# A change to a kernel

A Trainium2 kernel in raw Bass for eight cores. Each change is traced through the code before it is run; then its result is given, and at the end why.

## The inputs

From the reference program:

~~~python
kernel_name = 'mk_vit_tower_d1_tok_img256_r4_15c676'
~~~

The reference program's inputs, by name, type and shape, before any split over the cores:

~~~text
x: float32 [32, 64, 64, 64]
L0_tok_ln_q_w: float32 [64]
L0_tok_ln_q_b: float32 [64]
L0_tok_Wq: float32 [64, 64]
L0_tok_ln_kv_w: float32 [64]
L0_tok_ln_kv_b: float32 [64]
L0_tok_Wkv: float32 [128, 64]
L0_tok_proj_w: float32 [64, 64]
L0_tok_proj_b: float32 [64]
L0_attn_f_in_proj_w: float32 [256, 64]
L0_attn_f_in_proj_b: float32 [256]
L0_attn_f_x_proj_w: float32 [384, 128]
L0_attn_f_x_proj_b: float32 [384]
L0_attn_f_dt_bias: float32 [128]
L0_attn_f_A_log: float32 [128, 16]
L0_attn_f_D_skip: float32 [128]
L0_attn_f_out_proj_w: float32 [64, 128]
L0_attn_f_out_proj_b: float32 [64]
L0_attn_b_in_proj_w: float32 [256, 64]
L0_attn_b_in_proj_b: float32 [256]
L0_attn_b_x_proj_w: float32 [384, 128]
L0_attn_b_x_proj_b: float32 [384]
L0_attn_b_dt_bias: float32 [128]
L0_attn_b_A_log: float32 [128, 16]
L0_attn_b_D_skip: float32 [128]
L0_attn_b_out_proj_w: float32 [64, 128]
L0_attn_b_out_proj_b: float32 [64]
L0_attn_norm_w: float32 [64]
L0_attn_norm_b: float32 [64]
L0_attn_conv_w: float32 [64, 1, 3]
L0_attn_conv_b: float32 [64]
L0_ffn_gate_w: float32 [64, 16]
L0_ffn_gate_b: float32 [16]
L0_ffn_w1: float32 [16, 64, 128]
L0_ffn_w2: float32 [16, 64, 128]
L0_ffn_w3: float32 [16, 128, 64]
~~~

## The kernel

This version passes the check below. Parts that the changes do not touch are left out, as marked.

~~~python
from contextlib import contextmanager
import concourse.bass as bass
from concourse import mybir
F32 = mybir.dt.float32
F16 = mybir.dt.float16
BF16 = mybir.dt.bfloat16
ALU = mybir.AluOpType
ACT = mybir.ActivationFunctionType
AX = mybir.AxisListType
CORES = 8
BATCH, C, SIDE, STRIDE, HEADS = 32 // CORES, 64, 64, 4, 8
T = (SIDE // STRIDE) ** 2
N = STRIDE * STRIDE
PIX = N * T
HALVES = 2
STEPS = BATCH // HALVES
COLS = STEPS * T
DI, SN = 128, 16
SP = DI // HEADS
EXPERTS, HID = 16, 128
EPS = 1e-5
BANK = 512
CH = 2 * BANK
# ... lines 24 to 58 stand in the diff
         ("lnq_w", 1), ("lnq_b", 1), ("lnkv_w", 1), ("lnkv_b", 1), ("proj_b", 1)]
for _d in "fb":
    PARTS += [(_d + "_win", 512), (_d + "_wx", 384), (_d + "_wo", 128 if _d == "f" else 64), (_d + "_alog", 16), (_d + "_bxi", 1),
              (_d + "_bz", 1), (_d + "_bdt", 1), (_d + "_dtb", 1), (_d + "_bB", 1), (_d + "_bC", 1),
              (_d + "_skip", 128), (_d + "_bo", 1)]
PARTS += [("norm_w", 1), ("norm_b", 1), ("conv_w", 3), ("conv_b", 1), ("gate", 32), ("gate_b", 16), ("rank", 16)]
# ... lines 65 to 70 left out
class Core:
    def __init__(self, nc):
# ... lines 73 to 78 left out
        self.rsel = nc.alloc_sbuf_tensor("rsel", [96, 4 * 128], BF16)
# ... lines 80 to 82 left out
        self.cols = nc.alloc_sbuf_tensor("cols", [128, 16], F32)
        self.neg_a = nc.alloc_sbuf_tensor("neg_a", [128, 2 * SP], F32)
        self.h = nc.alloc_sbuf_tensor("h", [128, COLS], F32)
        self.x = nc.alloc_sbuf_tensor("x_norm", [128, COLS], F32)
        self.wo_centred = nc.alloc_sbuf_tensor("wo_centred", [128, C], F32)
        self.w_raw = nc.alloc_sbuf_tensor("w_raw", [128, 2 * EXPERTS * HID], F32)
# ... lines 89 to 91 left out
        self.arena = nc.alloc_sbuf_tensor("arena", [128, self.arena_words], F32)
        self.psum = nc.alloc_psum_tensor("psum", [128, 8 * BANK], F32)
        self.used = 0
    def p(self, name, i=0, w=None):
        at, width = AT[name]
# ... lines 97 to 102 left out
    def stage(self):
        self.used, self.sems = 0, {}
        yield
        self.nc.all_engine_barrier()
        self.nc.clear_and_free_semaphores(list(self.sems.values()))
        self.nc.all_engine_barrier()
    def take(self, words, dtype=F32):
        at, self.used = self.used, self.used + words
        assert self.used <= self.arena_words, self.used
        view = self.arena[:, at:at + words]
        return view if dtype == F32 else view.bitcast(dtype)
    def bank(self, b, n=1):
        return self.psum[:, b * BANK:(b + n) * BANK]
def attention_and_tower(core, xin, params, bsel, rsel, weights, out):
    nc, p, S = core.nc, core.p, core.sem
# ... lines 118 to 132 left out
    rows = core.bank(4, 2)
# ... lines 134 to 136 left out
    core.used = 0
# ... lines 138 to 154 left out
    with nc.Block() as block:
        @block.sync
        def _(sp):
            def load_pixels(s):
                for c in range(KCH):
                    sp.dma_start(xt[s][:, chunk(c)], xin[s][:, chunk(c)]).then_inc(S(f"x_in{s}_{c}"), 16)
            load_pixels(0)
            sp.dma_start(core.pack[:, 0:EARLY], params[:, 0:EARLY]).then_inc(S("params_in"), 16)
            load_pixels(1)
            sp.dma_start(core.pack[:, EARLY:], params[:, EARLY:]).then_inc(S("late_params_in"), 16)
            sp.dma_start(core.bsel[:, :], bsel).then_inc(S("late_params_in"), 16)
            sp.dma_start(core.rsel[:, :], rsel).then_inc(S("late_params_in"), 16)
            for kept, source in zip((core.w_raw, core.sel, core.w3), weights):
                sp.dma_start(kept[:, :], source).then_inc(core.weights_in, 16)
            tower_sync(sp, core, t, tower_sem, out)
        @block.gpsimd
        def _(pool):
            def mean(s, par):
                for c in range(KCH):
                    pool.wait_ge(S(f"x_in{s}_{c}"), 16)
                pool.wait_ge(S("rf_sum"), s)
                x = xt[par]
                pool.tensor_tensor(mean_t, x[:, 0:8 * T], x[:, 8 * T:16 * T], ALU.add).then_inc(S("mean_part"), 1)
# ... lines 178 to 184 left out
                pool.tensor_tensor(rf, mean_t[:, 0:T], mean_t[:, T:2 * T], ALU.add).then_inc(S("rf_sum"), 1)
            def step(s, par, front, back, pre):
                if pre:
                    mean(s + 1, 1 - par)
                if front:
                    pool.wait_ge(S("s_exp"), s + 1)
                    pool.tensor_tensor(gain, prob, rstd[par], ALU.mult).then_inc(S("gain"), 1)
                    pool.wait_ge(S("gain"), s + 1)
                    pool.wait_ge(S("inv_den"), s + 1)
                    pool.tensor_tensor(by_n(prob), by_n(gain), bcast_n(rden, N), ALU.mult).then_inc(S("prob"), 1)
                if s == STEPS:
                    for c in range(2):
                        pool.wait_ge(S("av"), KCH * (s - 1) + c + 1)
                        early = by_n(v[1 - par])[:, :, c * TQ:(c + 1) * TQ]
                        pool.tensor_tensor(early[:, 0:8], early[:, 0:8], early[:, 8:16], ALU.add).then_inc(S("av_half"), 1)
# ... lines 200 to 202 left out
        def _(act):
            def pre_x(s, c):
                if s > 0 and c == 0:
                    act.wait_ge(S("sum_x2"), s)
                act.wait_ge(S(f"x_in{s}_{c}"), 16)
                act.activation(xsq[:, chunk(c)], xt[s][:, chunk(c)], ACT.Square).then_inc(S("x_sq"), 1)
            def pre_rf(s):
                act.wait_ge(S("rf_sum"), s + 1)
                act.activation(rf_sq, rf, ACT.Square, scale=1.0 / N).then_inc(S("rf_sq"), 1)
# ... lines 212 to 215 left out
            def pre_q_square(s):
                act.wait_ge(S("q_stats"), s + 1)
                act.activation(q_musq, small[:, 0:T], ACT.Square, scale=1.0 / N).then_inc(S("q_musq"), 1)
            def pre_q_rstd(s):
# ... lines 220 to 222 left out
                act.activation(q_rstd, q_rstd, ACT.Exp, scale=-0.5).then_inc(S("q_rstd"), 1)
            def pre_x_square(s):
# ... lines 225 to 227 left out
                act.activation(musq, rows, ACT.Square).then_inc(S("x_musq"), 1)
            def pre_x_rstd(s, par):
# ... lines 230 to 232 left out
                act.activation(rstd[par], rstd[par], ACT.Exp, scale=-0.5).then_inc(S("x_rstd"), 1)
            def v_out(s, par, c):
                act.wait_ge(S("v_mm"), KCH * s + c + 1)
                act.activation(v[par][:, c * CH:(c + 1) * CH], v_slot(s, c), ACT.Copy).then_inc(S("v_out"), 1)
            def step(s, par, front, back, pre):
# ... lines 238 to 253 left out
                if front:
                    act.wait_ge(S("s_centred"), s + 1)
                    act.activation(prob, prob, ACT.Exp).then_inc(S("s_exp"), 1)
# ... lines 257 to 264 left out
                if front:
                    act.wait_ge(S("prob"), s + 1)
                    act.activation(hi, prob, ACT.Copy).then_inc(S("prob_hi"), 1)
# ... lines 268 to 280 left out
            act.activation(core.neg_a[:, SP:2 * SP], p("b_alog"), ACT.Exp).then_inc(S("a_exp"), 1)
# ... lines 282 to 284 left out
        def _(dve):
            def mean_first():
                dve.wait_ge(S("x_in0_0"), 16)
                for c in range(1, KCH):
# ... lines 289 to 291 left out
                    dve.tensor_tensor(mean_t[:, 0:CH], xt[0][:, chunk(0)] if c == 1 else mean_t[:, 0:CH],
                                      xt[0][:, chunk(c)], ALU.add).then_inc(S("mean_first"), 1)
# ... lines 294 to 297 left out
                dve.tensor_tensor(rf, mean_t[:, 0:T], mean_t[:, T:2 * T], ALU.add).then_inc(S("rf_sum"), 1)
            def scale_weights():
# ... lines 300 to 302 left out
                dve.tensor_scalar(scaled[:, 256:384], p("wv"), p("lnkv_w"), None, ALU.mult).then_inc(S("fold_scaled"), 1)
            def fold():
# ... lines 305 to 309 left out
                dve.tensor_scalar(core.cols[:, 0:1], fold_cols[:, 0:1], C ** -0.5, None, ALU.mult).then_inc(S("folded"), 1)
            def fold_out_bias():
                dve.wait_ge(S("bias_o_mm"), 1)
                dve.tensor_tensor(core.cols[:, 2:3], fold_cols[:, 2:3], p("proj_b"), ALU.add).then_inc(S("bias_o"), 1)
            def fold_late():
# ... lines 315 to 324 left out
                dve.tensor_scalar(core.neg_a[:, :], core.neg_a[:, :], -1.0, None, ALU.mult).then_inc(S("folded"), 1)
            def pre_q_var(s):
                dve.wait_ge(S("q_musq"), s + 1)
                dve.tensor_tensor(q_rstd, small[:, T:2 * T], q_musq, ALU.subtract).then_inc(S("q_var"), 1)
            def pre_q(s):
                dve.wait_ge(S("q_rstd"), s + 1)
                dve.wait_ge(S("q_mm"), s + 1)
                dve.tensor_tensor(q, qb[:, 0:T], q_rstd, ALU.mult).then_inc(S("q_scaled"), 1)
                dve.wait_ge(S("q_scaled"), s + 1)
                dve.wait_ge(S("folded"), 1)
                dve.tensor_scalar(q, q, q_bias, None, ALU.add).then_inc(S("q_out"), 1)
            def pre_x(s, par):
                dve.wait_ge(S("sum_x2"), s + 1)
                dve.wait_ge(S("x_musq"), s + 1)
                dve.tensor_tensor(rstd[par], rows, musq, ALU.subtract).then_inc(S("x_var"), 1)
# ... lines 340 to 348 left out
            def split_prob(s):
# ... lines 350 to 352 left out
                dve.scalar_tensor_tensor(prob16, hi, p("dup"), prob, ALU.mult, ALU.add).then_inc(S("prob16"), 1)
            def weigh_v(s, par, c):
# ... lines 355 to 358 left out
                dve.tensor_tensor(quarter, by_n(prob_slot(s, c)), quarter, ALU.mult).then_inc(S("av"), 1)
# ... lines 360 to 366 left out
            def halve_last(s, w):
                dve.wait_ge(S("av"), KCH * (s + 1))
                late = by_n(w)[:, :, T // 2:T]
                dve.tensor_tensor(late[:, 0:8], late[:, 0:8], late[:, 8:16], ALU.add).then_inc(S("av_part"), 1)
                dve.wait_ge(S("av_half"), 2)
            def finish(s):
                dve.wait_ge(S("o_mm"), s + 1)
                dve.wait_ge(S("h_base"), s + 1)
                cols = core.h[:, bass.ds(s * T, T)]
                dve.tensor_tensor(cols, qb[:, T:2 * T], cols, ALU.add).then_inc(S("h_out"), 1)
            def step(s, par, front, back, pre):
# ... lines 378 to 395 left out
                if front:
# ... lines 397 to 400 left out
                    dve.tensor_tensor(prob, rows, rstd[par], ALU.mult).then_inc(S("s_scaled"), 1)
# ... lines 402 to 441 left out
        def _(pe):
            def quarters(weights, source):
                for half in range(2):
                    for g in range(4):
                        view = by_n(source)[:, half * 8:half * 8 + 8, g * TQ:(g + 1) * TQ]
# ... lines 447 to 456 left out
            def fold_out_bias():
                pe.wait_ge(S("folded"), 1)
                pe.matmul(fold_cols[:, 2:3], p("proj"), core.cols[:, 1:2], start=True, stop=True).then_inc(S("bias_o_mm"), 1)
# ... lines 460 to 477 left out
            def pre_sum(s, par):
                for c in range(KCH):
                    pe.wait_ge(S(f"x_in{s}_{c}"), 16)
# ... lines 481 to 576 left out
            schedule(step)
            tower_rest()
class Tower:
    def __init__(self, core):
        take = core.take
        self.w_high, self.w_low = (take(EXPERTS * HID, F16) for _ in range(2))
# ... lines 583 to 601 stand in the diff
        self.top, self.pick, self.second_top, self.ratio, self.weight = (take(PICKS) for _ in range(5))
        self.dispatch_parts = take(PICKS * EXPERTS, F16)
# ... lines 604 to 611 stand in the diff
        self.z_bank = [self.y_bank[1]] + [self.high_bank] * 3
        self.b_bank = [self.y_bank[0]] + [self.high_bank] * 3
        self.h1_bank = [core.bank(b) for b in (0, 1)]
        self.h2_bank = [core.bank(b) for b in (2, 3)]
        self.d_bank = [core.bank(b) for b in (6, 7)]
    def norm_banks(self, i):
        if i in (0, 1, 5):
            bank = {0: self.y_bank[0], 1: self.high_bank, 5: self.y_bank[1]}[i]
            return bank[:, 0:T], bank[:, T:2 * T]
        return self.low_bank[:, 0:T], self.high_bank[:, 0:T]
    def out_bank(self, r):
        return self.y_bank[1] if r == 3 else self.low_bank
    def route_banks(self, j):
        bank = self.y_bank[j]
# ... lines 626 to 631 stand in the diff
    p, x, h = core.p, core.x[:, :], core.h[:, :]
    def centre(i):
        j = i % 2
        if i < 2:
            pe.wait_ge(core.sem("h_out"), j + 1)
        if i >= 4:
            pe.wait_ge(S("h_out"), j + 1)
        pe.matmul(t.norm_banks(i)[0], p("center"), half(h, j), start=True, stop=True).then_inc(S("centred"), 1)
    def variance(i):
        pe.wait_ge(S("squares"), i + 1)
        if i in (2, 3, 4):
            pe.wait_ge(S("b_out"), min(i, 4))
        pe.matmul(t.norm_banks(i)[1], p("mean"), t.square[i % 2], start=True, stop=True).then_inc(S("variance"), 1)
    def project_in(r, name):
        d, j = RUNS[r]
        pe.wait_ge(S("x_ready"), r + 1)
        if r == 1:
            pe.wait_ge(S("c_out"), 1)
        at, bank = {"xi": (0, t.low_bank), "z": (256, t.z_bank[r])}[name]
        for q in range(HALVES):
            mm = pe.matmul(bank[:, q * T:(q + 1) * T], p(d + "_win", at + 128 * q, 128), half(x, j), start=True, stop=True)
        mm.then_inc(S(f"{name}_mm"), 1)
    def project_xi(r, name):
        d, _ = RUNS[r]
# ... lines 656 to 674 stand in the diff
            pe.wait_ge(S("b_out"), 1)
        if r == 1:
            pe.wait_ge(S("z"), 1)
        if r >= 2:
            pe.wait_ge(S("gated"), r - 1)
# ... lines 680 to 691 stand in the diff
        pe.wait_ge(S("gated"), r + 1)
        if r < 3:
            pe.wait_ge(S("c_out"), min(r + 2, 4))
        weights = core.wo_centred[:, :] if d == "f" else p("b_wo")
        for q in range(HALVES):
            mm = pe.matmul(t.out_bank(r)[64 * q:64 * q + 64, 0:T], weights, t.gate[:, q * T:(q + 1) * T],
                           start=True, stop=True)
        mm.then_inc(S("centred" if d == "f" else "o_mm"), 1)
    def gate_logits(j):
        pe.wait_ge(S("x_ready"), 5 + j)
        for i in range(T // 128):
            mm = pe.matmul(t.route_banks(j)[0][:, 32 * i:32 * i + 32], x[:, j * T + 128 * i:j * T + 128 * i + 128],
                           p("gate"), start=True, stop=True)
        mm.then_inc(S("logits_mm"), 1)
    def turn_dispatch(j):
        pe.wait_ge(S("dispatch_parts"), 2 * j + 2)
        for i in range(T // 128):
            mm = pe.transpose(t.route_banks(j)[1][:, 128 * i:128 * i + 128], t.dispatch_parts[:, 64 * i:64 * i + 64],
                              core.sel[:, 2 * EXPERTS * 128:])
        mm.then_inc(S("turned"), 1)
    def expert_in(j, e):
        n = EXPERTS * j + e
# ... lines 714 to 721 stand in the diff
                pe.wait_ge(S("scan"), SP * 4)
            if n >= 2:
                pe.wait_ge(S(used), n - 1)
            pe.matmul(bank[n % 2], t.w_high[:, at:at + HID], t.tokens[j], start=True, stop=False)
            pe.matmul(bank[n % 2], t.w_low[:, at:at + HID], t.tokens[j], start=False, stop=True).then_inc(S(name), 1)
# ... lines 727 to 742 left out
    def first(k):
# ... lines 744 to 747 left out
        if k == 2:
            project_in(0, "xi")
        if k == 3:
            project_xi(0, "dtp")
    def rest():
        centre(1)
        project_xi(0, "b")
        project_xi(0, "c")
        variance(1)
        project_in(0, "z")
        project_in(1, "xi")
# ... lines 759 to 784 stand in the diff
                    centre(4)
                if k == at.get("variance"):
                    variance(r + 1)
                if k == at.get("gate"):
                    gate_logits(0)
                if k == at.get("turn"):
                    turn_dispatch(0)
                if k == at.get("xi"):
                    project_in(r + 1, "xi")
# ... lines 794 to 797 left out
        for e in range(EXPERTS):
# ... lines 799 to 805 left out
            if e == PE_LAST["centre"]:
                centre(5)
            if e == PE_LAST["variance"]:
                variance(5)
            if e == PE_LAST["gate"]:
                gate_logits(1)
            if e == PE_LAST["turn"]:
                turn_dispatch(1)
        for e in range(EXPERTS):
            expert_in(1, e)
            expert_out(EXPERTS + e - 2)
# ... lines 817 to 830 stand in the diff
        act.wait_ge(S("centred"), i + 1)
        if i >= 2:
            act.wait_ge(S("variance"), i - 1)
        bias = core.cols[:, 5:6] if i in (2, 3) else 0.0
        act.activation(t.square[i % 2], t.norm_banks(i)[0], ACT.Square, bias=bias).then_inc(S("squares"), 1)
    def inverse_root(i):
        act.wait_ge(S("variance"), i + 1)
# ... lines 838 to 841 left out
        act.activation(t.rstd[i % 2], t.rstd[i % 2], ACT.Exp, scale=-0.5).then_inc(S("rstd"), 1)
    def silu_xi(r):
        d, _ = RUNS[r]
        act.wait_ge(S("xi_mm"), r + 1)
        if r >= 2:
            act.wait_ge(S("y_mm"), 4 * (r - 2) + 1)
            act.wait_ge(S("dx"), r - 1)
        act.activation(t.xi[r % 2], t.low_bank, ACT.Silu, bias=p("f_bxi") if d == "f" else core.cols[:, 6:7])\
           .then_inc(S("xi"), 1)
    def silu_z(r):
        d, _ = RUNS[r]
        act.wait_ge(S("z_mm"), r + 1)
        if r >= 2:
            act.wait_ge(S("gated"), r - 1)
        act.activation(t.zs[r % 2], t.z_bank[r], ACT.Silu, bias=p("f_bz") if d == "f" else core.cols[:, 7:8])\
           .then_inc(S("z"), 1)
    def softplus(r):
        b_dt = core.cols[:, 3:4] if RUNS[r][0] == "f" else core.cols[:, 4:5]
        act.wait_ge(S("dtp_mm"), r + 1)
        if r >= 1:
# ... lines 862 to 868 stand in the diff
        act.activation(t.soft, t.soft, ACT.Exp, scale=-1.0).then_inc(S("dt_exp"), 1)
        act.wait_ge(S("dt_exp"), r + 1)
        act.activation(t.soft, t.soft, ACT.Ln, bias=1.0).then_inc(S("dt_ln"), 1)
    def plain(r, name, out, bank):
        d, _ = RUNS[r]
        act.wait_ge(S(f"{name}_mm"), r + 1)
# ... lines 875 to 898 stand in the diff
        act.activation(t.conv, t.conv, ACT.Gelu, bias=p("conv_b")).then_inc(S("conv_gelu"), 1)
        act.preload_act_table_set("natural_log_exp_and_others")
    def tokens_high(j):
        act.wait_ge(S("x_ready"), 5 + j)
        if j:
            act.wait_ge(S("tokens"), 3)
        act.activation(t.x16_high, half(x, j), ACT.Copy).then_inc(S("x16_high"), 1)
        for q in range(HALVES):
            act.activation(t.tokens[j][0:64, q * T:(q + 1) * T], x[64 * q:64 * q + 64, j * T:(j + 1) * T], ACT.Copy)\
               .then_inc(S("tokens"), 1)
    def ratio_exp(j):
        act.wait_ge(S("gap"), j + 1)
        act.activation(t.ratio, t.ratio, ACT.Exp).then_inc(S("ratio"), 1)
    def dispatch_out(j):
        act.wait_ge(S("turned"), j + 1)
        act.activation(t.dispatch[j][0:64, :], t.route_banks(j)[1], ACT.Copy).then_inc(S("dispatch"), 1)
    def silu_hidden(n):
        act.wait_ge(S("h1_mm"), n + 1)
        if n >= 2:
# ... lines 918 to 932 stand in the diff
    inverse_root(0)
    act.preload_act_table_set("silu_and_others")
    silu_xi(0)
    act.preload_act_table_set("natural_log_exp_and_others")
    softplus(0)
    square(1)
# ... lines 939 to 945 stand in the diff
                square(r + 1)
            if k == at.get("root"):
                inverse_root(r + 1)
            if k == at.get("silu"):
                act.preload_act_table_set("silu_and_others")
# ... lines 951 to 965 left out
    for e in range(EXPERTS):
# ... lines 967 to 973 left out
        if e == ACT_LAST["tokens"]:
            tokens_high(1)
        if e == ACT_LAST["ratio"]:
            act.preload_act_table_set("natural_log_exp_and_others")
            ratio_exp(1)
            act.preload_act_table_set("silu_and_others")
        if e == ACT_LAST["dispatch"]:
            dispatch_out(1)
# ... lines 982 to 1011 stand in the diff
        j = i % 2
        out, bias = half(x, j), 0.0
        if i in (2, 3):
# ... lines 1015 to 1049 stand in the diff
        if r >= 1:
            dve.wait_ge(S("centred" if r < 3 else "o_mm"), 2 + r if r < 3 else 1)
        dve.tensor_tensor(t.gate, t.y_bank[r % 2], t.zs[r % 2], ALU.mult).then_inc(S("gated"), 1)
    def convolve():
        dve.wait_ge(S("x_ready"), 2)
        dve.tensor_scalar(t.conv, x, p("conv_w", 1, 1), None, ALU.mult).then_inc(S("conv"), 1)
        dve.wait_ge(S("conv"), 1)
        after, before = by_seq(t.conv)[:, :, 1:T], by_seq(t.conv)[:, :, 0:T - 1]
        dve.scalar_tensor_tensor(after, by_seq(x)[:, :, 0:T - 1], p("conv_w", 0, 1), after, ALU.mult, ALU.add)\
           .then_inc(S("conv"), 1)
        dve.wait_ge(S("conv"), 2)
        dve.scalar_tensor_tensor(before, by_seq(x)[:, :, 1:T], p("conv_w", 2, 1), before, ALU.mult, ALU.add)\
           .then_inc(S("conv"), 1)
    def add_conv():
        dve.wait_ge(S("conv_gelu"), 1)
        dve.tensor_tensor(h, h, t.conv, ALU.add).then_inc(S("conv_added"), 1)
# ... lines 1066 to 1071 left out
    def tokens_low(j):
        dve.wait_ge(S("x16_high"), j + 1)
        for q in range(HALVES):
            rows = slice(64 * q, 64 * q + 64)
            low = dve.tensor_tensor(t.tokens[j][64:128, q * T:(q + 1) * T], x[rows, j * T:(j + 1) * T],
                                    t.x16_high[rows, :], ALU.subtract)
        low.then_inc(S("tokens"), 1)
# ... lines 1079 to 1084 left out
    def rows(view):
# ... lines 1086 to 1090 left out
    def logits(j):
# ... lines 1092 to 1104 left out
    def pick_second(j):
# ... lines 1106 to 1109 left out
        dve.tensor_tensor(t.ratio, t.second_top, t.top, ALU.subtract).then_inc(S("gap"), 1)
# ... lines 1111 to 1120 left out
    def split_dispatch(j):
# ... lines 1122 to 1127 left out
        parts = t.dispatch_parts.rearrange("p (t k u) -> p k t u", k=2, u=HALVES * EXPERTS)
        dve.tensor_copy(parts[:, 0], flat).then_inc(S("dispatch_parts"), 1)
        dve.wait_ge(S("dispatch_parts"), 2 * j + 1)
        dve.tensor_tensor(parts[:, 1], flat, parts[:, 0], ALU.subtract).then_inc(S("dispatch_parts"), 1)
    def gate_hidden(n):
        dve.wait_ge(S("h2_mm"), n + 1)
        dve.wait_ge(S("h1_act"), n + 1)
        if n >= HIDDENS:
            dve.wait_ge(S("expert_mm"), n - HIDDENS + 1)
        dve.tensor_tensor(t.hidden[n % HIDDENS], t.h2_bank[n % 2], t.act_h[n % 2], ALU.mult).then_inc(S("h12"), 1)
    def weigh_hidden(n):
        dve.wait_ge(S("d_mm"), n + 1)
        dve.wait_ge(S("h12"), n + 1)
        dve.tensor_tensor(t.hidden[n % HIDDENS], t.d_bank[n % 2], t.hidden[n % HIDDENS], ALU.mult).then_inc(S("hidden"), 1)
    def add_experts(j):
        dve.wait_ge(S("expert_mm"), EXPERTS * (j + 1))
        dve.tensor_tensor(half(h, j), t.y_bank[j][:, 0:T], half(h, j), ALU.add).then_inc(S("y_added"), 1)
    def first():
        scale(0)
# ... lines 1147 to 1169 stand in the diff
                if k == at.get("scale"):
                    scale(r + 1)
                if k == at.get("logits"):
                    logits(0)
                    pick_top(t.top, t.first)
                if k == at.get("second"):
                    pick_second(0)
                if k == at.get("tokens"):
                    tokens_low(0)
                if k == at.get("weights"):
# ... lines 1180 to 1194 stand in the diff
            if e == DVE_LAST["add"]:
                add_backward(3)
            if e == DVE_LAST["scale"]:
                scale(5)
            if e == DVE_LAST["logits"]:
                logits(1)
                pick_top(t.top, t.first)
            if e == DVE_LAST["second"]:
# ... lines 1203 to 1212 left out
        for e in range(EXPERTS):
            weigh_hidden(EXPERTS + e - 1)
            gate_hidden(EXPERTS + e)
            if e == 2:
                add_experts(0)
        weigh_hidden(2 * EXPERTS - 1)
# ... lines 1219 to 1234 stand in the diff
    sp.wait_ge(core.out_written, 32)
def program(nc, xin, params, bsel, rsel, ffn16, wmoe, w3, out):
    core = Core(nc)
    with core.stage():
        attention_and_tower(core, xin, params, bsel, rsel, (wmoe, ffn16, w3), out)
def kernel(**inputs):
    import numpy as np
    import concourse.bacc as bacc
    from concourse.bass_utils import run_bass_kernel_spmd
    I = {k: np.asarray(v) for k, v in inputs.items()}
    f32 = np.float32
    def col(v):
        return np.asarray(v, f32).reshape(-1, 1)
    def both(v):
        return np.concatenate([col(v), col(v)])
    def diag(w):
        z = np.zeros_like(w)
        return np.concatenate([np.concatenate([w, z], 1), np.concatenate([z, w], 1)], 0)
    i = np.arange(128)
    same_half = (i[:, None] // 64 == i[None] // 64)
    mean = (same_half / 64).astype(f32)
    center = (np.eye(128) - same_half / 64).astype(f32)
# ... lines 1257 to 1273 stand in the diff
        return quads(ph(w))
    kv = I["L0_tok_Wkv"]
    pieces = {"mean": mean, "sum_c": sum_c, "sum_d": sum_d, "center": center, "ysel": ysel, "dup": dup,
              "wq": diag(I["L0_tok_Wq"].T), "wk": diag(kv[:64].T), "wv": diag(kv[64:].T),
              "proj": diag(I["L0_tok_proj_w"].T), "lnq_w": both(I["L0_tok_ln_q_w"]),
              "lnq_b": both(I["L0_tok_ln_q_b"]), "lnkv_w": both(I["L0_tok_ln_kv_w"]),
              "lnkv_b": both(I["L0_tok_ln_kv_b"]), "proj_b": both(I["L0_tok_proj_b"])}
    for d in "fb":
        a = {k[len("L0_attn_f_"):]: v for k, v in I.items() if k.startswith(f"L0_attn_{d}_")}
        xi_w, z_w = xd(a["in_proj_w"][:DI]).T, ph(a["in_proj_w"][DI:]).T
# ... lines 1284 to 1296 stand in the diff
               "conv_w": np.concatenate([conv, conv]), "conv_b": both(I["L0_attn_conv_b"]),
               "gate": diag(I["L0_ffn_gate_w"]), "gate_b": np.tile(I["L0_ffn_gate_b"].reshape(1, -1), (128, 1)),
               "rank": np.tile(np.arange(EXPERTS, 0, -1).astype(f32).reshape(1, -1), (128, 1))}
    params = np.concatenate([pieces[name] for name, _ in PARTS], 1).astype(f32)
    x = I["x"].reshape(CORES, HALVES, STEPS, C, T // 16, STRIDE, 16, STRIDE)
    x = np.ascontiguousarray(x.transpose(0, 2, 1, 3, 5, 7, 4, 6).reshape(CORES, STEPS, 128, PIX))
    moe = [np.concatenate([w, w]) for w in (I["L0_ffn_w1"].transpose(1, 0, 2).reshape(C, -1),
                                            I["L0_ffn_w2"].transpose(1, 0, 2).reshape(C, -1))]
# ... lines 1305 to 1318 left out
~~~

## The check

Each version is built for the chip and then run in the instruction-level simulator with its race detector on. The run must end, and the outputs must be finite and agree with the reference within bounds. A version can fail by a data race, a semaphore race, a deadlock, NaN or inf, wrong values, a read of memory that it has not written, or a refusal by the build. The simulator fills memory that was never written with NaN and refuses most reads of bytes that still belong to an earlier tile.

## Change 1, to the kernel above

~~~diff
--- before.py
+++ after.py
@@ -24,35 +24,37 @@
 KCH = PIX // CH
 RUNS = [("f", 0), ("f", 1), ("b", 0), ("b", 1)]
 WIDE = HALVES * T
-DECAYS, STATES, HIDDENS = 16, 16, 4
+LANDINGS, DECAYS, STATES, HIDDENS = 8, 8, 16, 4
+PAIRS = N // 2
+PIECES = [(k, 2) for k in range(0, N - 2, 2)] + [(N - 2, 1), (N - 1, 1)]
 PICKS = HALVES * T // 128
 PE_AT = [
-    {"skip": 1, "quads": 4, "xi": -1, "dtp": 7, "b": 11, "c": 8},
-    {"skip": 1, "quads": 7, "xi": 6, "dtp": 8, "b": 10, "c": 10, "last": -1, "out": 1, "variance": 3},
-    {"skip": 1, "quads": 6, "xi": 6, "dtp": 9, "b": 10, "c": 10, "last": -1, "out": 1, "variance": 3},
-    {"skip": 1, "quads": 6, "last": -1, "out": 1, "centre": 4, "variance": 5, "gate": 6, "turn": 12},
+    {"skip": 0, "dtp": 4, "b": 5, "c": 5},
+    {"skip": 1, "out": 1, "variance": 2, "xi": 3, "dtp": 4, "b": 5, "c": 5},
+    {"skip": 1, "out": 1, "variance": 2, "xi": 3, "dtp": 4, "b": 5, "c": 5},
+    {"skip": 1, "out": 1, "centre": 3, "variance": 3, "gate": 5, "turn": 7},
 ]
 ACT_AT = [
-    {"silu": 5, "softplus": 13, "parts": 15},
-    {"silu": 15, "softplus": 15, "parts": 15, "square": 5, "root": 9},
-    {"silu": 15, "softplus": 15, "parts": 15, "square": 5, "root": 9},
-    {"square": 11, "root": 13},
+    {"silu": 3, "softplus": 6, "parts": 7},
+    {"square": 4, "root": 5, "silu": 6, "softplus": 6, "parts": 7},
+    {"square": 4, "root": 5, "silu": 6, "softplus": 6, "parts": 7},
+    {"square": 6, "root": 7},
 ]
 DVE_AT = [
-    {"dt": 9, "dx": 9, "dx_rest": 12, "dx_low": 13},
-    {"dt": 10, "dx": 10, "dx_rest": 13, "dx_low": 14, "gated": 0, "scale": 5},
-    {"dt": 10, "dx": 10, "dx_rest": 13, "dx_low": 14, "gated": 0, "scale": 3},
-    {"gated": 0, "add": 3, "scale": 5, "logits": 7, "second": 10, "tokens": 7, "weights": 10, "parts": 11},
+    {},
+    {"conv": 0, "gated": 0, "scale": 2},
+    {"gated": 0, "scale": 2},
+    {"gated": 0, "add": 1, "scale": 3, "logits": 4, "second": 5, "tokens": 4, "weights": 6, "parts": 6},
 ]
 POOL_AT = [
-    {"dt_rest": 9, "dt_low": 10},
-    {"dt_rest": 9, "dt_low": 11},
-    {"dt_rest": 10, "dt_low": 11},
+    {"chain": 4},
+    {"chain": 4},
+    {"chain": 4},
+    {"low_weights": (0, 1, 2, 3)},
 ]
 PE_LAST = {"states": 0, "out": 1, "centre": 4, "variance": 5, "gate": 8, "turn": 15}
 ACT_LAST = {"square": 3, "root": 6, "tokens": 8, "ratio": 12, "dispatch": 15}
 DVE_LAST = {"gated": 1, "add": 3, "scale": 7, "logits": 9, "second": 10, "tokens": 12, "weights": 13, "parts": 14}
-DX_HIGH_FIRST = [False, True, True, False]
 TQ = T // 4
 PARTS = [("mean", 128), ("sum_c", 32), ("sum_d", 32), ("center", 128), ("ysel", 128), ("dup", 1),
          ("wq", 128), ("wk", 128), ("wv", 128), ("proj", 128),
@@ -583,19 +585,17 @@
         self.square = [take(T) for _ in range(2)]
         self.rstd = [take(T) for _ in range(2)]
         self.xi, self.zs, self.bm, self.cm = ([take(WIDE)] for _ in range(4))
-        self.soft, self.dt, self.dx = (take(WIDE) for _ in range(3))
-        self.rest = {"dt": take(WIDE), "dx": take(WIDE)}
-        self.source = {"dt": self.dt, "dx": self.dx}
-        self.parts = {n: [take(WIDE // 2, BF16) for _ in range(3)] for n in ("dt", "dx")}
-        self.rows = {n: [take(4 * WIDE // 2, BF16)] for n in ("dt", "dx")}
-        self.decay = [take(WIDE) for _ in range(DECAYS)]
+        self.soft, self.dt, self.dx, self.rest = (take(WIDE) for _ in range(4))
+        self.parts = [take(WIDE // 2, BF16) for _ in range(3)]
+        self.rows = [take(4 * WIDE // 2, BF16)]
+        self.landing = take(LANDINGS * WIDE)
+        self.decay = take(DECAYS * WIDE)
         for pair in (self.xi, self.zs, self.bm, self.cm):
             pair.append(take(WIDE))
-        for pair in self.rows.values():
-            pair.append(take(4 * WIDE // 2, BF16))
+        self.rows.append(take(4 * WIDE // 2, BF16))
         self.conv = take(COLS)
         self.gate = take(WIDE)
-        self.state = [take(WIDE) for _ in range(STATES)]
+        self.state = take(STATES * WIDE)
         self.x16_high = take(T // 2, F16)
         self.tokens = [take(WIDE // 2, F16) for _ in range(2)]
         self.logits, self.first, self.second, self.key = (take(PICKS * EXPERTS) for _ in range(4))
@@ -604,8 +604,8 @@
         self.dispatch = [take(T // 2, F16) for _ in range(2)]
         self.act_h = [take(WIDE) for _ in range(2)]
         self.hidden = [take(WIDE) for _ in range(HIDDENS)]
-        self.dt_bank = [core.bank(b) for b in (0, 1)]
-        self.dx_bank = [core.bank(b) for b in (2, 3)]
+        self.dx_bank = core.bank(0, 4)
+        self.dt_rows = [core.nc.dram_tensor(f"dt_rows{r}", (DI, WIDE), F32).ap() for r in range(len(RUNS))]
         self.y_bank = [core.bank(b) for b in (4, 5)]
         self.low_bank = core.bank(6)
         self.high_bank = core.bank(7)
@@ -626,6 +626,9 @@
         return bank[:, 0:PICKS * EXPERTS], bank.bitcast(F16)[0:4 * EXPERTS, BANK:BANK + T]
 def half(view, j):
     return view[:, j * T:(j + 1) * T]
+def wide(view, n, w):
+    at = n * WIDE % view.shape[-1]
+    return view[:, at:at + w * WIDE]
 def by_seq(view):
     return view.rearrange("p (s t) -> p s t", t=T)
 def tower_tensor(pe, core, t, S):
@@ -656,19 +659,16 @@
         i, bank, freed = {"dtp": (0, t.low_bank, "xi"), "b": (1, t.b_bank[r], "z" if r else "xi"), "c": (2, t.low_bank, "dt_relu")}[name]
         pe.wait_ge(S(freed), r + 1)
         pe.matmul(bank, p(d + "_wx", 128 * i, 128), t.xi[r % 2], start=True, stop=True).then_inc(S(f"{name}_mm"), 1)
-    def spread_one(r, k, name, bank, used):
-        n = SP * r + k
-        j, m = divmod(k, 4)
-        if k == 0:
-            pe.wait_ge(S(f"{name}_rows"), 48 * (r + 1))
-        if n >= 2:
-            pe.wait_ge(S(used), n - 1)
-        pe.matmul(bank[n % 2], core.rsel[:, 128 * j:128 * j + 128], t.rows[name][r % 2][0:96, m * WIDE:(m + 1) * WIDE],
-                  start=True, stop=True).then_inc(S(f"{name}_mm"), 1)
-    def spread_dx(r, k):
-        spread_one(r, k, "dx", t.dx_bank, "scan")
-    def spread_dt(r, k):
-        spread_one(r, k, "dt", t.dt_bank, "decay")
+    def spread_dx(r, i):
+        for k in (2 * i, 2 * i + 1):
+            n = SP * r + k
+            j, m = divmod(k, 4)
+            if k == 0:
+                pe.wait_ge(S("dx_rows"), 48 * (r + 1))
+            if n >= 4:
+                pe.wait_ge(S("scan"), n - 3)
+            pe.matmul(wide(t.dx_bank, n, 1), core.rsel[:, 128 * j:128 * j + 128],
+                      t.rows[r % 2][0:96, m * WIDE:(m + 1) * WIDE], start=True, stop=True).then_inc(S("dx_mm"), 1)
     def skip(r):
         d, _ = RUNS[r]
         if r == 0:
@@ -680,12 +680,10 @@
         pe.matmul(t.y_bank[r % 2], p(d + "_skip"), t.xi[r % 2], start=True, stop=False)
     def sum_states(r, j):
         quad = 4 * r + j
-        pe.wait_ge(S("ch"), (SP - 1) * r + min(4 * j + 4, SP - 1))
-        if j == 3:
-            pe.wait_ge(S("last_ch"), r + 1)
+        pe.wait_ge(S("ch"), SP * r + 4 * j + 4)
         for m in range(4):
             mm = pe.matmul(t.y_bank[r % 2][32 * m:32 * m + 32, :], p("ysel", 32 * j, 32),
-                           t.state[(4 * quad + m) % STATES], start=False, stop=(j == 3))
+                           wide(t.state, 4 * quad + m, 1), start=False, stop=(j == 3))
         mm.then_inc(S("y_mm"), 1)
     def project_out(r):
         d, j = RUNS[r]
@@ -714,8 +712,8 @@
         if e == 0:
             pe.wait_ge(S("tokens"), 3 * j + 3)
         if n == 0:
-            pe.wait_ge(S("w_split"), 2)
-            pe.wait_ge(S("decay"), SP * 4)
+            pe.wait_ge(S("w_split"), 1 + len(POOL_AT[3]["low_weights"]))
+            pe.wait_ge(S("scan"), SP * 4 - 2)
         for which, bank, name, used in ((0, t.h1_bank, "h1_mm", "h1_act"), (1, t.h2_bank, "h2_mm", "h12")):
             at = (which * EXPERTS + e) * HID
             if n == 0 and which == 1:
@@ -759,26 +757,17 @@
         project_in(1, "z")
         for r in range(4):
             at = PE_AT[r]
-            spread_dt(r, 0)
-            spread_dt(r, 1)
-            if at.get("last") == -2:
-                sum_states(r - 1, 3)
             spread_dx(r, 0)
             spread_dx(r, 1)
-            if at.get("last") == -1:
+            if r > 0:
                 sum_states(r - 1, 3)
-            for k in range(SP):
-                for ahead in (2 * k + 2, 2 * k + 3):
-                    if ahead < SP:
-                        spread_dt(r, ahead)
-                if k + 2 < SP:
+            for k in range(PAIRS):
+                if k + 2 < PAIRS:
                     spread_dx(r, k + 2)
                 if k == at["skip"]:
                     skip(r)
-                if k == at.get("last"):
-                    sum_states(r - 1, 3)
-                if k - at["quads"] in (0, 4, 8):
-                    sum_states(r, (k - at["quads"]) // 4)
+                if k in (2, 4, 6):
+                    sum_states(r, k // 2 - 1)
                 if k == at.get("out"):
                     project_out(r - 1)
                 if k == at.get("centre"):
@@ -817,14 +806,24 @@
         for n in range(2 * EXPERTS - 2, 2 * EXPERTS):
             expert_out(n)
     return first, rest
-def split_parts(engine, t, S):
-    def part_rest(r, name):
-        engine.wait_ge(S(f"{name}_part"), 3 * r + 1)
-        engine.tensor_tensor(t.rest[name], t.source[name], t.parts[name][0], ALU.subtract).then_inc(S(f"{name}_rest"), 1)
-    def part_low(r, name):
-        engine.wait_ge(S(f"{name}_part"), 3 * r + 2)
-        engine.tensor_tensor(t.parts[name][2], t.rest[name], t.parts[name][1], ALU.subtract).then_inc(S(f"{name}_part"), 1)
-    return part_rest, part_low
+def tower_chain(engine, t, S):
+    def add_dt(r):
+        engine.wait_ge(S("dt_ln"), r + 1)
+        engine.wait_ge(S("dt_relu"), r + 1)
+        engine.tensor_tensor(t.dt, t.dt, t.soft, ALU.add).then_inc(S("dt"), 1)
+    def times_xi(r):
+        engine.wait_ge(S("dt"), r + 1)
+        engine.wait_ge(S("xi"), r + 1)
+        if r >= 1:
+            engine.wait_ge(S("dx_part"), 3 * r)
+        engine.tensor_tensor(t.dx, t.dt, t.xi[r % 2], ALU.mult).then_inc(S("dx"), 1)
+    def part_rest(r):
+        engine.wait_ge(S("dx_part"), 3 * r + 1)
+        engine.tensor_tensor(t.rest, t.dx, t.parts[0], ALU.subtract).then_inc(S("dx_rest"), 1)
+    def part_low(r):
+        engine.wait_ge(S("dx_part"), 3 * r + 2)
+        engine.tensor_tensor(t.parts[2], t.rest, t.parts[1], ALU.subtract).then_inc(S("dx_part"), 1)
+    return add_dt, times_xi, part_rest, part_low
 def tower_scalar(act, core, t, S):
     p, x = core.p, core.x[:, :]
     def square(i):
@@ -862,7 +861,7 @@
             act.wait_ge(S("dt"), r)
         act.activation(t.soft, t.low_bank, ACT.Abs, bias=b_dt).then_inc(S("dt_abs"), 1)
         if r >= 1:
-            act.wait_ge(S("dt_rest"), r)
+            act.wait_ge(S("dt_saved"), 16 * r)
             act.wait_ge(S("dx"), r)
         act.activation(t.dt, t.low_bank, ACT.Relu, bias=b_dt).then_inc(S("dt_relu"), 1)
         act.wait_ge(S("dt_abs"), r + 1)
@@ -875,24 +874,26 @@
         if r >= 2:
             act.wait_ge(S("y_mm"), 4 * (r - 1))
         act.activation(out, bank, ACT.Identity, bias=p(f"{d}_b{name.upper()}")).then_inc(S(f"{name}_out"), 1)
-    def part_high(r, name):
-        act.wait_ge(S(name), r + 1)
+    def part_high(r):
+        act.wait_ge(S("dx"), r + 1)
         if r >= 1:
-            act.wait_ge(S(f"{name}_rows"), 48 * r)
-        act.activation(t.parts[name][0], t.source[name], ACT.Copy).then_inc(S(f"{name}_part"), 1)
-    def part_middle(r, name):
-        act.wait_ge(S(f"{name}_rest"), r + 1)
-        act.activation(t.parts[name][1], t.rest[name], ACT.Copy).then_inc(S(f"{name}_part"), 1)
-    def decay(r, k):
-        n = SP * r + k
-        act.wait_ge(S("dt_mm"), n + 1)
-        if n >= DECAYS:
-            act.wait_ge(S("scan"), n - DECAYS + 1)
-        if n == 0:
-            act.wait_ge(S("starts"), DECAYS)
-        at = SP * (r // 2) + 4 * (k % 4) + k // 4
-        act.activation(by_seq(t.decay[n % DECAYS])[:, :, 1:T], by_seq(t.dt_bank[n % 2])[:, :, 1:T], ACT.Exp,
-                       scale=core.neg_a[:, at:at + 1]).then_inc(S("decay"), 1)
+            act.wait_ge(S("dx_rows"), 48 * r)
+        act.activation(t.parts[0], t.dx, ACT.Copy).then_inc(S("dx_part"), 1)
+    def part_middle(r):
+        act.wait_ge(S("dx_rest"), r + 1)
+        act.activation(t.parts[1], t.rest, ACT.Copy).then_inc(S("dx_part"), 1)
+    def decay(r, i):
+        for k in (2 * i, 2 * i + 1):
+            n = SP * r + k
+            if k % 2 == 0:
+                act.wait_ge(S(f"dt_in{n % LANDINGS}"), 16 * (n // LANDINGS + 1))
+            if n >= DECAYS:
+                act.wait_ge(S("scan"), n - DECAYS + 1)
+            if n == 0:
+                act.wait_ge(S("starts"), 1)
+            at = SP * (r // 2) + 4 * (k % 4) + k // 4
+            act.activation(by_seq(wide(t.decay, n, 1))[:, :, 1:T], by_seq(wide(t.landing, n, 1))[:, :, 1:T], ACT.Exp,
+                           scale=core.neg_a[:, at:at + 1]).then_inc(S("decay"), 1)
     def gelu():
         act.preload_act_table_set("gelu_and_others")
         act.wait_ge(S("conv"), 3)
@@ -918,15 +919,10 @@
             act.wait_ge(S("h12"), n - 1)
         act.activation(t.act_h[n % 2], t.h1_bank[n % 2], ACT.Silu).then_inc(S("h1_act"), 1)
     def split(r):
-        part_high(r, "dt")
-        if DX_HIGH_FIRST[r]:
-            part_high(r, "dx")
         plain(r, "b", t.bm[r % 2], t.b_bank[r])
-        part_middle(r, "dt")
-        if not DX_HIGH_FIRST[r]:
-            part_high(r, "dx")
+        part_high(r)
         plain(r, "c", t.cm[r % 2], t.low_bank)
-        part_middle(r, "dx")
+        part_middle(r)
     act.wait_ge(core.weights_in, 48)
     act.activation(t.w_high, core.w_raw[:, :], ACT.Copy).then_inc(S("w_split"), 1)
     square(0)
@@ -939,7 +935,7 @@
     split(0)
     inverse_root(1)
     for r in range(4):
-        for k in range(SP):
+        for k in range(PAIRS):
             decay(r, k)
             at = ACT_AT[r]
             if k == at.get("square"):
@@ -982,30 +978,33 @@
     for e in range(EXPERTS):
         silu_hidden(EXPERTS + e)
 def tower_gpsimd(pool, core, t, S):
-    part_rest, part_low = split_parts(pool, t, S)
-    def times_c(r, k):
+    add_dt, times_xi, part_rest, part_low = tower_chain(pool, t, S)
+    def times_c(r, k, w):
         n = SP * r + k
-        pool.wait_ge(S("scan"), n + 1)
+        pool.wait_ge(S("scan"), n + w)
         if k == 0:
             pool.wait_ge(S("c_out"), r + 1)
-        part = t.state[n % STATES]
-        pool.tensor_tensor(part, part, t.cm[r % 2], ALU.mult).then_inc(S("ch"), 1)
-    def split_weights():
+        part = wide(t.state, n, w).rearrange("p (k c) -> p k c", c=WIDE)
+        pool.tensor_tensor(part, part, t.cm[r % 2].unsqueeze(1).to_broadcast([128, w, WIDE]), ALU.mult).then_inc(S("ch"), w)
+    def low_weights(i, n):
+        cols = slice(i * 2 * EXPERTS * HID // n, (i + 1) * 2 * EXPERTS * HID // n)
         pool.wait_ge(S("w_split"), 1)
-        pool.tensor_tensor(t.w_low, core.w_raw[:, :], t.w_high, ALU.subtract).then_inc(S("w_split"), 1)
+        pool.tensor_tensor(t.w_low[:, cols], core.w_raw[:, cols], t.w_high[:, cols], ALU.subtract).then_inc(S("w_split"), 1)
     pool.wait_ge(core.sem("h_out"), 1)
-    for buffer in t.decay:
-        pool.memset(by_seq(buffer)[:, :, 0:1], 0.0).then_inc(S("starts"), 1)
-    split_weights()
+    pool.memset(by_seq(t.decay)[:, :, 0:1], 0.0).then_inc(S("starts"), 1)
     for r in range(4):
-        for k in range(SP - 1):
-            times_c(r, k)
-            if r < 3 and k == POOL_AT[r]["dt_rest"]:
-                part_rest(r + 1, "dt")
-            if r < 3 and k == POOL_AT[r]["dt_low"]:
-                part_low(r + 1, "dt")
+        at = POOL_AT[r]
+        for i, (k, w) in enumerate(PIECES):
+            times_c(r, k, w)
+            if i == at.get("chain"):
+                add_dt(r + 1)
+                times_xi(r + 1)
+                part_rest(r + 1)
+                part_low(r + 1)
+            if i in at.get("low_weights", ()):
+                low_weights(i, len(at["low_weights"]))
 def tower_vector(dve, core, t, S):
-    part_rest, part_low = split_parts(dve, t, S)
+    add_dt, times_xi, part_rest, part_low = tower_chain(dve, t, S)
     p, x, h = core.p, core.x[:, :], core.h[:, :]
     def scale(i):
         dve.wait_ge(S("rstd"), i + 1)
@@ -1015,35 +1014,21 @@
             out, bias = half(x, j)[:, ::-1], core.cols[:, 5:6]
         dve.scalar_tensor_tensor(out, t.norm_banks(i)[0], bias, t.rstd[i % 2], ALU.add, ALU.mult)\
            .then_inc(S("x_ready"), 1)
-    def add_dt(r):
-        dve.wait_ge(S("dt_ln"), r + 1)
-        dve.wait_ge(S("dt_relu"), r + 1)
-        dve.tensor_tensor(t.dt, t.dt, t.soft, ALU.add).then_inc(S("dt"), 1)
-    def times_xi(r):
-        dve.wait_ge(S("dt"), r + 1)
-        dve.wait_ge(S("xi"), r + 1)
-        if r >= 1:
-            dve.wait_ge(S("dx_part"), 3 * r)
-        dve.tensor_tensor(t.dx, t.dt, t.xi[r % 2], ALU.mult).then_inc(S("dx"), 1)
-    def inject(r, k):
+    def inject(r, i):
+        n = SP * r + 2 * i
+        if i == 0:
+            dve.wait_ge(S("b_out"), r + 1)
+        dve.wait_ge(S("dx_mm"), n + 2)
+        pair = wide(t.dx_bank, n, 2).rearrange("p (k c) -> p k c", c=WIDE)
+        dve.tensor_tensor(pair, pair, t.bm[r % 2].unsqueeze(1).to_broadcast([128, 2, WIDE]), ALU.mult).then_inc(S("inject"), 2)
+    def scan(r, k, w):
         n = SP * r + k
-        if k == 0:
-            dve.wait_ge(S("b_out"), r + 1)
-        dve.wait_ge(S("dx_mm"), n + 1)
-        dve.tensor_tensor(t.dx_bank[n % 2], t.dx_bank[n % 2], t.bm[r % 2], ALU.mult).then_inc(S("inject"), 1)
-    def scan(r, k):
-        n = SP * r + k
-        dve.wait_ge(S("decay"), n + 1)
-        dve.wait_ge(S("inject"), n + 1)
+        dve.wait_ge(S("decay"), n + w)
+        dve.wait_ge(S("inject"), n + w)
         if n >= STATES and n % 4 == 0:
             dve.wait_ge(S("y_mm"), (n - STATES) // 4 + 1)
-        dve.tensor_tensor_scan(t.state[n % STATES], t.decay[n % DECAYS], t.dx_bank[n % 2], 0.0, ALU.mult, ALU.add)\
-           .then_inc(S("scan"), 1)
-    def times_c_last(r):
-        dve.wait_ge(S("scan"), SP * (r + 1))
-        dve.wait_ge(S("c_out"), r + 1)
-        part = t.state[(SP * (r + 1) - 1) % STATES]
-        dve.tensor_tensor(part, part, t.cm[r % 2], ALU.mult).then_inc(S("last_ch"), 1)
+        dve.tensor_tensor_scan(wide(t.state, n, w), wide(t.decay, n, w), wide(t.dx_bank, n, w), 0.0, ALU.mult, ALU.add)\
+           .then_inc(S("scan"), w)
     def gated(r):
         dve.wait_ge(S("y_mm"), 4 * r + 4)
         dve.wait_ge(S("z"), r + 1)
@@ -1147,23 +1132,20 @@
     def rest():
         add_dt(0)
         times_xi(0)
-        for name in ("dt", "dx"):
-            part_rest(0, name)
-            part_low(0, name)
+        part_rest(0)
+        part_low(0)
         scale(1)
         convolve()
         for r in range(4):
             at = DVE_AT[r]
-            if at.get("gated") == -1:
-                gated(r - 1)
-            for k in range(SP):
+            for k in range(PAIRS):
                 inject(r, k)
-                scan(r, k)
-                if k == SP - 1:
-                    times_c_last(r)
+                for piece, w in PIECES:
+                    if piece // 2 == k:
+                        scan(r, piece, w)
                 if k == at.get("gated"):
                     gated(r - 1)
-                if r == 1 and k == 1:
+                if k == at.get("conv"):
                     add_conv()
                 if k == at.get("add"):
                     add_backward(2)
@@ -1180,15 +1162,6 @@
                     weigh(0)
                 if k == at.get("parts"):
                     split_dispatch(0)
-                if k == at.get("dt"):
-                    add_dt(r + 1)
-                if k == at.get("dx"):
-                    times_xi(r + 1)
-                for name in ("dt", "dx"):
-                    if k == at.get(name + "_rest"):
-                        part_rest(r + 1, name)
-                    if k == at.get(name + "_low"):
-                        part_low(r + 1, name)
         for e in range(EXPERTS):
             if e == DVE_LAST["gated"]:
                 gated(3)
@@ -1219,16 +1192,33 @@
         add_experts(1)
     return first, rest
 def tower_sync(sp, core, t, S, out):
-    def stack(r, name):
+    def save_dt(r):
+        sp.wait_ge(S("dt"), r + 1)
+        sp.dma_start(t.dt_rows[r], t.dt).then_inc(S("dt_saved"), 16)
+    def land_dt(r, i):
+        n = SP * r + 2 * i
+        j, m = divmod(2 * i, 4)
+        if i == 0:
+            sp.wait_ge(S("dt_saved"), 16 * (r + 1))
+        if n >= LANDINGS:
+            sp.wait_ge(S("decay"), n - LANDINGS + 2)
+        heads = t.dt_rows[r][32 * j:32 * j + 32, :].rearrange("(h m) c -> h (m c)", m=4)[:, m * WIDE:(m + 2) * WIDE]
+        sp.dma_start(wide(t.landing, n, 2), heads.unsqueeze(0).to_broadcast([SN, HEADS, 2 * WIDE]))\
+          .then_inc(S(f"dt_in{n % LANDINGS}"), 16)
+    def stack_dx(r):
         if r >= 2:
-            sp.wait_ge(S(f"{name}_mm"), SP * (r - 1))
+            sp.wait_ge(S("dx_mm"), SP * (r - 1))
         for i in range(3):
-            sp.wait_ge(S(f"{name}_part"), 3 * r + i + 1)
-            sp.dma_start(t.rows[name][r % 2][32 * i:32 * i + 32, :].rearrange("r (m c) -> r m c", m=4),
-                         t.parts[name][i]).then_inc(S(f"{name}_rows"), 16)
+            sp.wait_ge(S("dx_part"), 3 * r + i + 1)
+            sp.dma_start(t.rows[r % 2][32 * i:32 * i + 32, :].rearrange("r (m c) -> r m c", m=4), t.parts[i])\
+              .then_inc(S("dx_rows"), 16)
     for r in range(4):
-        stack(r, "dt")
-        stack(r, "dx")
+        save_dt(r)
+        land_dt(r, 0)
+        land_dt(r, 1)
+        stack_dx(r)
+        for i in range(2, PAIRS):
+            land_dt(r, i)
     for j in range(2):
         sp.wait_ge(S("y_added"), j + 1)
         sp.dma_start(half(out, j), half(core.h[:, :], j)).then_inc(core.out_written, 16)
@@ -1257,17 +1247,19 @@
     r = np.arange(32)
     sum_c = ((i[:, None] // 64 == (r[None] % 16) // 8) / 64).astype(f32)
     sum_d = (i[:, None] // 8 == r[None] % 16).astype(f32)
-    ysel = np.concatenate([(8 * j + i[:, None] // 16 == r[None]) for j in range(4)], 1).astype(f32)
+    ysel = np.concatenate([(8 * j + i[:, None] % 8 == r[None]) for j in range(4)], 1).astype(f32)
     dup = -((i % 32) // 16).astype(f32).reshape(-1, 1)
     bsel = np.concatenate([(i[:, None] // 32 == g) & (i[:, None] % 16 == i[None] // 8) for g in range(4)], 1)
     r96 = np.arange(96)
-    rsel = np.concatenate([r96[:, None] % 32 == 8 * j + i[None] // 16 for j in range(4)], 1)
+    rsel = np.concatenate([r96[:, None] % 32 == 8 * j + i[None] % 8 for j in range(4)], 1)
     r128 = np.arange(128)
     dsel = np.concatenate([np.tile(((r128[:, None] < 64) & (r128[:, None] % 32 == 16 * q + e)), (1, 128))
                            for e in range(EXPERTS) for q in range(2)], 1)
     ident = np.eye(128)
     def ph(w):
         return w.reshape((HEADS, SP) + w.shape[1:]).swapaxes(0, 1).reshape((DI,) + w.shape[1:])
+    def nh(w):
+        return w.reshape((HEADS, SN) + w.shape[1:]).swapaxes(0, 1).reshape(w.shape)
     def quads(w):
         return w.reshape((4, DI // 4) + w.shape[1:]).swapaxes(0, 1).reshape(w.shape)
     def xd(w):
@@ -1284,13 +1276,13 @@
         zero = np.zeros_like(xi_w)
         top, bottom = (lambda w: np.concatenate([w, zero])), (lambda w: np.concatenate([zero, w]))
         xp, xb = a["x_proj_w"], a["x_proj_b"]
-        rows = np.concatenate([xd(xp[:DI]), xp[DI:]])
+        rows = np.concatenate([xd(xp[:DI]), nh(xp[DI:2 * DI]), nh(xp[2 * DI:])])
         pieces |= {d + "_win": np.concatenate([top(xi_w), bottom(xi_w), top(z_w), bottom(z_w)], 1),
                    d + "_wx": xd(rows.T), d + "_wo": np.concatenate([ph(a["out_proj_w"].T).T] * 2) if d == "f" else ph(a["out_proj_w"].T),
-                   d + "_alog": a["A_log"].reshape(HEADS, SP, SN).swapaxes(1, 2).reshape(HEADS * SN, SP),
+                   d + "_alog": a["A_log"].reshape(HEADS, SP, SN).transpose(2, 0, 1).reshape(SN * HEADS, SP),
                    d + "_bxi": col(xd(a["in_proj_b"][:DI])), d + "_bz": col(ph(a["in_proj_b"][DI:])),
                    d + "_bdt": col(xd(xb[:DI])), d + "_dtb": col(xd(a["dt_bias"])),
-                   d + "_bB": col(xb[DI:2 * DI]), d + "_bC": col(xb[2 * DI:]), d + "_skip": quads(np.diag(ph(a["D_skip"]))),
+                   d + "_bB": col(nh(xb[DI:2 * DI])), d + "_bC": col(nh(xb[2 * DI:])), d + "_skip": quads(np.diag(ph(a["D_skip"]))),
                    d + "_bo": both(a["out_proj_b"])}
     conv = I["L0_attn_conv_w"].reshape(C, 3)
     pieces |= {"norm_w": both(I["L0_attn_norm_w"]), "norm_b": both(I["L0_attn_norm_b"]),
~~~

### Trace

1. Hunks in order.
 - Constants: `LANDINGS` 8, `DECAYS` 8 (was 16), `PAIRS` 8, nine `PIECES`, and the `*_AT` tables recast, for eight trips or, in `POOL_AT`, for the nine pieces.
 - `Tower`: merged `landing`, `decay`, `state`; one `rest`, three `parts`, two `rows`; `dx_bank` = banks 0-3; new DRAM `dt_rows`. `wide` is added.
 - PE: `spread_dt` goes, `spread_dx` works in pairs, `sum_states` waits only on `ch`, `expert_in` waits change, and the loop is `range(PAIRS)`.
 - `tower_chain` replaces `split_parts`; it runs on DVE for run 0 and on Pool afterwards.
 - ACT: `softplus` waits on `dt_saved`, `decay` reads `landing`, `split` is dx only.
 - Pool: `times_c` by pieces, one `starts` memset, `low_weights` in quarters.
 - DVE: paired `inject`, scan of width `w`. SP: `save_dt`, `land_dt`, `stack_dx`. Host: partition order becomes state*8+head.

2. Numbers: T=256, WIDE=512, SP=16, STATES=16. `wide(view, n, 2)` is only called with even n, and all ring sizes are even (4, 8, 8, 16). No pair straddles a wrap.

3. Arena. Words through `cm` end at 7168. Old decay was [13312, 21504). New landing is [11008, 15104) and decay [15104, 19200). The early memset waits only on the attention's first `h_out`. 15104-13312 = 1792 = 7*256, so it touches a subset of the columns that the old memset touched after the same wait. Landing is written after `dt` reaches 1, which comes from DVE's `rest`. The arena shrinks, so space closes.

4. Layout. `land_dt` takes rows 32j+4h+m of dt, replicated 16 times with the head inner, giving partition 8s+h. `rsel` uses `i[None] % 8`, `ysel` uses `i[:, None] % 8`, `_alog` is transposed to (SN, HEADS, SP), and B and C pass through `nh`. All agree. The DMA's [128,1024] against [16,8,1024] has equal element counts in equal order.

5. Do landing slots race? Pair n waits `decay >= n-6`, so n-8 and n-7 have been read. `dt_in{0,2,4,6}` each rise by 16 per reuse, and `decay` waits for 16*(n//8+1). `decay` at n waits `scan >= n-7`, so slot n-8 is consumed. Closed. The DRAM rows are read after `dt_saved >= 16*(r+1)`; a DMA's full increment means that its data landed.

6. dx banks: matmul n goes to bank n%4 and waits `scan >= n-3`, so n-4 is scanned. `inject` waits `dx_mm >= n+2`. PE therefore writes one pair of banks while DVE uses the other; no collision. The Trainium skill (PSUM) limits VectorE to one PSUM tensor input; both `inject` and `scan` take one PSUM and one SBUF input. Scan chaining across a pair is cut by the zero decay at each sequence start.

7. Chain on Pool: `times_xi` waits `dx_part >= 3*r`; `part_rest` and `part_low` each wait on an ACT increment that itself follows the Pool write. `t.dt` is rewritten only after `dt_saved` and `dx`. `parts` is rewritten after `dx_rows >= 48*r`. Ordered.

8. Weights: `w_split` reaches 1+4 = 5, which `expert_in` awaits. h1 banks 0 and 1 wait `scan >= 62`, which covers n=60, 61. Closed.

9. Progress coupling of PE and DVE. At trip k PE first issues `spread_dx(r, k + 2)`, whose later matmul is n = 16r+2k+5 and waits `scan >= 16r+2k+2`. DVE reaches that count after the scan of its own trip k. So anything PE does at trip k needs DVE to have scanned trip k. A DVE wait placed at trip k can be served only by PE work at trips up to k, since at k+1 PE needs DVE's next scan.

10. Test run 1: DVE `scale(2)` at trip 2. PE `variance` at 2 needs scan 22; DVE has 16+6 = 22. ACT `root` at 5 needs `decay` of n=27, so scan 20. Passes. PE dtp at 4, ACT `silu` and `softplus` at 6 need scan up to 22. Passes.

11. Run transition: Pool blocks at piece 4 for `dt_ln(r+1)`. ACT reaches trip 6 with scan 16r+6 and trip 7 with 16r+8. PE at trip 6 wants `ch` 16r+12, but dtp and b, c sit at 4 and 5. No cycle in the printed lines.

12. Run 3. DVE `gated(2)` at 0 and `add` at 1, PE `out` at 1: needs scan 52, and DVE has it before `add`. DVE `scale(4)` at 3: PE centre and variance at 3 need scan 56 = 48+8; ACT root at 7 needs `decay` of n=63, so scan 56. Exactly met.

13. Next, DVE `"logits": 4` against PE `"gate": 5`. DVE trip 4 scans n=56, 57, leaving `scan` at 58, then runs `logits(0)`. The body of `logits` is left out; its input is the `route_banks(0)[0]` region, written only by `gate_logits(0)`, which raises `logits_mm`. PE runs that at k == 5, after the head of the same trip: `if k + 2 < PAIRS: spread_dx(r, k + 2)` with k+2 = 7. There n = 48+14 = 62, and `pe.wait_ge(S("scan"), n - 3)` asks for 59.

14. Can anyone else bring `scan` to 59? Only DVE's `scan(3, 10, 2)` in trip 5 does, after `logits(0)` in program order. Can `logits_mm` come earlier? Its only printed increment is `gate_logits`, called for j=0 only at `at.get("gate")` in the loop. PE waits for DVE's scan and DVE waits for PE's gate matmul: a cycle that timing cannot open.

15. Did the old tables have it? Old PE gate was at 6 with `spread_dx(3, 8)` (n=56) waiting `scan >= 55`. DVE reached 48+7 = 55 at trip 6, and logits stood at 7, after the gate. The old rule DVE trip >= PE trip held; the new tables break it only here. The others in run 3 that follow (tokens 4, second 5, weights 6, parts 6, turn 7) come later and are not reached.

16. Weighing: layout, slot reuse, PSUM banks and chain semaphores close. The one fault is the run-3 cycle between `logits(0)` on DVE and `spread_dx(3, 7)` ahead of `gate_logits(0)` on PE. It rests on the unseen `logits` waiting for `logits_mm`; without that wait it would be a data race, which the passing version makes unlikely. Forecast: the run stops in a deadlock in run 3.

Verdict before the run: it deadlocks (chance of passing: 5 in 100).

### Result

The version deadlocked.

~~~text
DeadlockException: Deadlock detected!
simulate(): machine quiescent with 50 timeline(s) still parked — deadlock:
  core 0 I-1185: parked on SemWait { wait: SyncWait { sync_type: semaphore, id: 214, ant_name: Some("tower_logits_mm"), wait_mode: sem_ge_imm, wait_value: Some(1), wait_reg: None }, receive_overhead_ns: 7 }
  core 0 I-166: parked on SemWait { wait: SyncWait { sync_type: semaphore, id: 122, ant_name: Some("tower_y_added"), wait_mode: sem_ge_imm, wait_value: Some(1), wait_reg: None }, receive_overhead_ns: 0 }
  core 0 I-1981: parked on SemWait { wait: SyncWait { sync_type: semaphore, id: 135, ant_name: Some("tower_scan"), wait_mode: sem_ge_imm, wait_value: Some(59), wait_reg: None }, receive_overhead_ns: 29 }
[cut]
~~~

## Trying a fix

Steps 13 and 14 found this: I-1185 is DVE's `logits(0)` parked on `tower_logits_mm` at 1, and I-1981 is PE's `spread_dx(3, 7)` parked on `tower_scan` at 59, ahead of `gate_logits(0)`. I-166, SP's output wait, follows; the rest is cut.

~~~diff
--- before.py
+++ after.py
@@ -33,5 +33,5 @@
     {"skip": 1, "out": 1, "variance": 2, "xi": 3, "dtp": 4, "b": 5, "c": 5},
     {"skip": 1, "out": 1, "variance": 2, "xi": 3, "dtp": 4, "b": 5, "c": 5},
-    {"skip": 1, "out": 1, "centre": 3, "variance": 3, "gate": 5, "turn": 7},
+    {"skip": 1, "out": 1, "centre": 3, "variance": 3, "gate": 4, "turn": 7},
 ]
 ACT_AT = [
~~~

At trip 4 PE needs `scan` 58 for `spread_dx(3, 6)`, `ch` 56 and `x_ready` 5. DVE supplies 58 just before `logits(0)`, and `scale(4)` ran at trip 3, after `gated(2)` read `y_bank[0]`. The gate matmul can then run. The later pairs also fit: parts 6 before turn 7, and `ch` 60 after trip 5. Some risk stays in the left-out bodies and in faults that the stop hid in the expert phase. Chance of passing: 86 in 100.

The patched version passed the check.

The pass confirms that `"gate": 4` opens the cycle in run 3 and that no further fault showed in the simulator; the patched version was not run on a chip. The patch cures the fault. It adds no wait and keeps the paired loop, but places the gate matmuls ahead of `spread_dx(3, 7)` in PE's order. By the printed waits, moving DVE's `logits` to trip 5 would also serve; that was not run.

## Why change 1 failed

The deciding rule comes from the code: each engine runs its stream in order, so a wait must not stand ahead of the work that another engine needs before it can serve that wait. Before the change, PE's trip 6 asked for a `scan` count that DVE reached before `logits(0)` in its trip 7. A chip would hang too: the Trainium skill (Debugging Trainium Hangs) names an unsatisfiable set of semaphore waits as a cause (not run).

The trace in hindsight. Steps 13 and 14 decided it; 58, 59 and n = 62 recount correctly. Step 9 is false in "A DVE wait placed at trip k can be served only by PE work at trips up to k": `spread_dx` stops after k = 5, and trip 6 asks only `ch` 16r+12, which DVE's trip 5 scan lets Pool supply, so the bound fails from k = 5. Its "anything PE does at trip k needs DVE to have scanned trip k" fails for trips 6 and 7 likewise.

Step 10 is false in "PE dtp at 4, ACT `silu` and `softplus` at 6 need scan up to 22": 22 holds for ACT's trip 6, but PE's trip 4 issues n = 29 and waits `scan` >= 26; DVE has no wait there that this would close into a cycle. Step 13's "written only by `gate_logits(0)`" is too wide, since `route_banks(0)` lies in `y_bank[0]`, which `skip` and `sum_states` also write in runs 0 and 2; the logits themselves come only from `gate_logits(0)`.

Step 6 is false in "PE therefore writes one pair of banks while DVE uses the other": n = 18 waits `scan` >= 15 and may write bank 2 while the width-1 scan of n = 15 uses bank 3; the banks still differ. Steps 13 and 16 rested on the left-out `logits` body; the message's wait on `tower_logits_mm` settles that. The patched version's pass shows no further fault in the layout, landing ring and Pool chain in the simulator.

To carry over. When a loop's trips are merged and its placement tables rewritten, compare for each cross-engine handshake the semaphore count demanded at the head of the producer's trip with the count the consumer has already issued before it waits.
